# A change to a kernel

A Trainium2 kernel in raw Bass. Each change is traced through the code before it is run; then its result is given, and at the end why.

## The inputs

From the reference program:

~~~python
kernel_name = 'mk_adj_preln_d2_adj_512_bb5bd6'
~~~

The reference program's inputs, by name, type and shape:

~~~text
x: float32 [64, 256, 512]
adj: float32 [64, 256, 256]
L0_gnn_Wq_w: float32 [512, 512]
L0_gnn_Wq_b: float32 [512]
L0_gnn_Wk_w: float32 [512, 512]
L0_gnn_Wk_b: float32 [512]
L0_gnn_Wv_w: float32 [512, 512]
L0_gnn_Wv_b: float32 [512]
L1_gnn_W: float32 [512, 512]
L1_gnn_b: float32 [512]
~~~

## The kernel

This version passes the check below. Parts that the changes do not touch are left out, as marked.

~~~python
import concourse.bass as bass
from concourse import mybir
from contextlib import ExitStack
B, N, D = 64, 256, 512
P = 128
NT = N // P
DC = D // P
HD = D // 2
EPS = 1e-5
def gnn_program(nc, x, adj, wq, bq, wk, bk, wv, bv, w, b, out):
    fp32, f32r = mybir.dt.float32, mybir.dt.float32r
    ALU, ACT, AX = mybir.AluOpType, mybir.ActivationFunctionType, mybir.AxisListType
    ctx = ExitStack()
    with ctx:
        def sb(name, shape, dt=fp32):
            return ctx.enter_context(nc.sbuf_tensor(name, shape, dt))
        def sem(name):
            return ctx.enter_context(nc.semaphore(name))
        def sems(name, n=2):
            return [sem(f"{name}{k}") for k in range(n)]
        m_hi, m_lo = sb("m_hi", [P, DC, D], f32r), sb("m_lo", [P, DC, D], f32r)
        wvt_hi, wvt_lo = sb("wvt_hi", [P, DC, D], f32r), sb("wvt_lo", [P, DC, D], f32r)
# ... lines 23 to 27 left out
        ident = sb("ident", [P, P])
        eye = sb("eye", [P, NT, N])
        ones = sb("ones", [P, P])
        minus_half = sb("minus_half", [P, NT])
        bq_col, bk_col = sb("bq_col", [P, DC]), sb("bk_col", [P, DC])
        c_part, u_part, bb_part, bb_out = sb("c_part", [P, D]), sb("u_part", [P, D]), sb("bb_part", [P, 1]), sb("bb_out", [P, DC])
        x_in = sb("x_in", [P, NT, D])
        adj_in = sb("adj_in", [P, NT, N])
        adj_blocks = sb("adj_blocks", [P, NT, N])
        h = sb("h", [P, NT, D])
        h_dram = nc.dram_tensor("h_scratch", (N, D), fp32, kind="Internal").ap()
        h_blocks, ht = sb("h_blocks", [P, DC, N]), sb("ht", [P, DC, N])
        ht_hi, ht_lo = sb("ht_hi", [P, DC, N], f32r), sb("ht_lo", [P, DC, N], f32r)
        g_hi, g_lo = sb("g_hi", [P, DC, N], f32r), sb("g_lo", [P, DC, N], f32r)
        adjt = sb("adjt", [P, NT, N])
        e = sb("e", [P, NT, N])
        p = sb("p", [P, NT, N])
# ... lines 45 to 56 left out
        adj_kept = w_in[:, 0, :].rearrange("p (t n) -> p t n", t=NT)
        unused_h = w_in[:, 1:1 + NT, :]
        unused_a = w_in[:, 3, :].rearrange("p (t n) -> p t n", t=NT)
        st_x, st_1 = sb("st_x", [P, NT, 6]), sb("st_1", [P, NT, 6])
        mv_x, mv_1 = sb("mv_x", [P, NT, 2]), sb("mv_1", [P, NT, 2])
        ve_x, ve_1 = sb("ve_x", [P, NT]), sb("ve_1", [P, NT])
        rs_x, rs_1 = sb("rs_x", [P, NT]), sb("rs_1", [P, NT])
        sc_1 = sb("sc_1", [P, NT])
        nb_x, nb_1 = sb("nb_x", [P, NT]), sb("nb_1", [P, NT])
        vk = sb("vk", [P, NT])
        rsum, rsum1 = sb("rsum", [P, NT]), sb("rsum1", [P, NT])
        dn, d = sb("dn", [P, NT]), sb("d", [P, NT])
        rinv = sb("rinv", [P, NT])
        s_sum, sd = sb("s_sum", [P, NT]), sb("sd", [P, NT])
        ps = ctx.enter_context(nc.psum_tensor("ps", [P, 8, 512], fp32))
        G, Z, HT, V, O1, DR = 0, 2, 2, 4, 4, 7
        O = (6, 2)
        W_BANKS = (0, 1, 4, 5)
        C_BANK, U_BANK = 7, 6
        consts_ready, ident_ready = sem("consts_ready"), sem("ident_ready")
        ident_zero = sem("ident_zero")
        wqk_loaded, wv_loaded, w_loaded = sems("wqk_loaded", DC), sem("wv_loaded"), sem("w_loaded")
        columns_loaded, bias_rows_loaded = sem("columns_loaded"), sem("bias_rows_loaded")
        m_done, wvt_done = sem("m_done"), sem("wvt_done")
        m_hi_ready, m_lo_ready = sem("m_hi_ready"), sem("m_lo_ready")
        wvt_hi_ready, wvt_lo_ready = sem("wvt_hi_ready"), sem("wvt_lo_ready")
# ... lines 83 to 86 left out
        xb_loaded, h_stored, h_blocks_loaded = sem("xb_loaded"), sem("h_stored"), sem("h_blocks_loaded")
        ht_ready = sems("ht_ready")
        bn_x_done, mv_x_done, ve_x_done, rs_x_done, ln_x_ready = (
            sem("bn_x_done"), sem("mv_x_done"), sem("ve_x_done"), sem("rs_x_done"), sem("ln_x_ready"))
        bn_1_done, mv_1_done, ve_1_done, rs_1_done, sc_1_done, ln_1_ready = (
            sem("bn_1_done"), sem("mv_1_done"), sem("ve_1_done"), sem("rs_1_done"), sem("sc_1_done"),
            sem("ln_1_ready"))
        h_ready = sems("h_ready")
        rsum_ready, rsum1_ready, dn_ready, d_ready = (
            sem("rsum_ready"), sem("rsum1_ready"), sem("dn_ready"), sem("d_ready"))
        blocks_loaded, adjt_ready = sem("blocks_loaded"), sem("adjt_ready")
        dn_row_done = sem("dn_row_done")
        ht_done, ht_hi_ready, ht_lo_ready = sems("ht_done"), sems("ht_hi_ready"), sems("ht_lo_ready")
        vk_ready = sems("vk_ready")
        g_done, g_hi_ready, g_lo_ready = sems("g_done"), sems("g_hi_ready"), sems("g_lo_ready")
        v_done, v_hi_ready, v_lo_ready = sems("v_done"), sems("v_hi_ready"), sems("v_lo_ready")
        s_done, e_ready, p_ready = sems("s_done"), sems("e_ready"), sems("p_ready")
        p_hi_ready, p_lo_ready = sems("p_hi_ready"), sems("p_lo_ready")
        rinv_ready, o_done = sems("rinv_ready"), sems("o_done")
        xb_ready, x1_ready = sem("xb_ready"), sems("x1_ready")
        hat_hi_ready, hat_ready, hat_lo_ready = sem("hat_hi_ready"), sem("hat_ready"), sem("hat_lo_ready")
        h1_ready, h1_lo_ready = sems("h1_ready"), sems("h1_lo_ready")
        z_done, z_hi_ready, z_lo_ready = sems("z_done"), sems("z_hi_ready"), sems("z_lo_ready")
        s_sum_ready, sd_ready, x1b_ready = sem("s_sum_ready"), sem("sd_ready"), sems("x1b_ready")
        o1_done, y_ready = sems("o1_done"), sems("y_ready")
        block = ctx.enter_context(nc.Block())
        def load_blocks(sp, graph):
            rows = graph.rearrange("(i r t q j) -> q r t i j", i=N // 32, r=32, t=NT, q=P // 32, j=32)
            for q in range(P // 32):
                sp.dma_start(adj_blocks[q * 32:(q + 1) * 32].rearrange("r t (i j) -> r t i j", j=32),
                             rows[q]).then_inc(blocks_loaded, 16)
        def load_h_blocks(sp):
            rows = h_dram.rearrange("(g r) (c q j) -> q r c g j", r=32, c=DC, q=P // 32, j=32)
            for q in range(P // 32):
                sp.dma_start(h_blocks[q * 32:(q + 1) * 32].rearrange("r c (g j) -> r c g j", j=32),
                             rows[q]).then_inc(h_blocks_loaded, 16)
        def halves(row):
            return row.rearrange("p (a n) -> p a n", a=2)
        def steps(eng, step):
            step(0, prev=False, main=False, ahead=True)
            step(1, prev=False, main=True, ahead=True)
            step(2, prev=True, main=True, ahead=True, older=False)
            with eng.Fori(3, B - 1) as this:
                step(this, prev=True, main=True, ahead=True)
            step(B - 1, prev=True, main=True, ahead=True, second=False)
            step(B, prev=True, main=True, ahead=False, second=False)
            step(B + 1, prev=True, main=False, ahead=False, second=False)
        @block.sync
        def _(sp):
            for o in range(DC):
                sp.dma_start(wk_in[:, o, :], wk[o * P:(o + 1) * P, :]).then_inc(wqk_loaded[o], 16)
            sp.dma_start(x_in[:], x[0].rearrange("(t p) d -> p t d", p=P)).then_inc(x_loaded, 16)
            sp.dma_start(xb[:], x[0].rearrange("(t p) d -> p t d", p=P)).then_inc(xb_loaded, 16)
            sp.dma_start(adj_in[:], adj[0].rearrange("(t p) n -> p t n", p=P)).then_inc(adj_loaded, 16)
            load_blocks(sp, adj.rearrange("g n m -> (g n m)")[0:N * N])
            sp.dma_start(wv_in[:], wv.rearrange("(c p) d -> p c d", p=P)).then_inc(wv_loaded, 16)
            sp.dma_start(w_in[:], w.rearrange("(c p) d -> p c d", p=P)).then_inc(w_loaded, 16)
            adj_flat, x_flat = adj.rearrange("g n m -> (g n m)"), x.rearrange("g n d -> (g n d)")
            def step(this, prev, main, ahead, older=True, second=True):
                if main and ahead:
                    adj_next = adj_flat[bass.ds(sp.snap(this * (N * N)), N * N)]
                    sp.wait_ge(rsum_ready, this)
                    sp.dma_start(adj_in[:], adj_next.rearrange("(t p n) -> p t n", p=P, n=N)).then_inc(adj_loaded, 16)
                    sp.wait_ge(h_ready[0], this + 1)
                    sp.wait_ge(h_ready[1], this + 1)
                    if prev:
                        sp.wait_ge(h_blocks_loaded, (this - 1) * (16 * P // 32))
                    sp.dma_start(h_dram.rearrange("(t p) d -> p t d", p=P), h[:]).then_inc(h_stored, 16)
                if second:
                    x_second = x_flat[bass.ds(sp.snap((this + 1) * (N * D)), N * D)]
                    if not main:
                        sp.wait_ge(h_ready[0], this + 1)
                        sp.wait_ge(h_ready[1], this + 1)
                    sp.dma_start(x_in[:], x_second.rearrange("(t p d) -> p t d", p=P, d=D)).then_inc(x_loaded, 16)
                if main and prev:
                    x_this = x_flat[bass.ds(sp.snap((this - 1) * (N * D)), N * D)]
                    sp.wait_ge(x1_ready[0], this - 1)
                    sp.wait_ge(x1_ready[1], this - 1)
                    sp.dma_start(xb[:], x_this.rearrange("(t p d) -> p t d", p=P, d=D)).then_inc(xb_loaded, 16)
                if main and ahead:
                    sp.wait_ge(h_stored, this * 16)
                    if prev:
                        sp.wait_ge(ht_ready[1], this - 1)
                    load_h_blocks(sp)
                    sp.wait_ge(adjt_ready, this)
                    load_blocks(sp, adj_next)
                if prev:
                    for t in range(NT):
                        sp.wait_ge(y_ready[t], this - 1)
                        sp.dma_start(out[this - 2, t * P:(t + 1) * P, :], y[:, t, :]).then_inc(stored, 16)
            steps(sp, step)
            sp.wait_ge(stored, B * 16 * NT)
        @block.gpsimd
        def _(pool):
            pool.memset(ident[:], 0.0)
            pool.memset(eye[:], 0.0).then_inc(ident_zero, 1)
            pool.wait_ge(ident_zero, 1)
            pool.affine_select(out=ident[:], in_=ident[:], compare_op=ALU.not_equal, fill=1.0,
                               base=0, pattern=[[-1, P]], channel_multiplier=1).then_inc(ident_ready, 1)
            pool.affine_select(out=eye[:], in_=eye[:], compare_op=ALU.not_equal, fill=1.0, base=0,
                               pattern=[[P, NT], [-1, N]], channel_multiplier=1)
            pool.memset(minus_half[:], -0.5).then_inc(ident_ready, 1)
            pool.wait_ge(consts_ready, 1)
            pool.wait_ge(ident_ready, 2)
            def step(this, prev, main, ahead, older=True, second=True):
                if prev:
                    pool.wait_ge(adjt_ready, this - 1)
                    pool.wait_ge(p_lo_ready[1], this - 1)
                    if main:
                        pool.wait_ge(ht_lo_ready[1], this)
                    if older:
                        pool.wait_ge(z_done[1], this - 2)
                    pool.tensor_tensor(hat_hi[:], adjt[:], eye[:], ALU.add).then_inc(hat_hi_ready, 1)
                    pool.tensor_tensor(hat[:], adjt[:], eye[:], ALU.add).then_inc(hat_ready, 1)
                    pool.wait_ge(hat_ready, this - 1)
                    pool.tensor_tensor(hat_lo[:], hat[:], hat_hi[:].bitcast(fp32), ALU.subtract).then_inc(hat_lo_ready, 1)
                    pool.wait_ge(ve_1_done, this - 1)
                    pool.tensor_tensor(rs_1[:], ve_1[:], minus_half[:], ALU.pow).then_inc(rs_1_done, 1)
                if main:
                    if prev:
                        pool.wait_ge(d_ready, this - 1)
                    pool.wait_ge(rsum_ready, this)
                    pool.tensor_tensor(rsum1[:], rsum[:], ones[:, 0:NT], ALU.add).then_inc(rsum1_ready, 1)
                    pool.wait_ge(rsum1_ready, this)
                    pool.tensor_tensor(dn[:], rsum1[:], minus_half[:], ALU.pow).then_inc(dn_ready, 1)
                    if not prev:
                        pool.wait_ge(bias_rows_loaded, 32)
                    pool.wait_ge(xb_loaded, this * 16)
                    for t in range(NT):
                        last = pool.tensor_tensor(xb[:, t, :], xb[:, t, :], bv_row[:], ALU.add)
                    last.then_inc(xb_ready, 1)
                if ahead and not main:
                    pool.wait_ge(ve_x_done, this + 1)
                    pool.tensor_tensor(rs_x[:], ve_x[:], minus_half[:], ALU.pow).then_inc(rs_x_done, 1)
                if second:
                    pool.wait_ge(ve_x_done, this + 2)
                    pool.tensor_tensor(rs_x[:], ve_x[:], minus_half[:], ALU.pow).then_inc(rs_x_done, 1)
            steps(pool, step)
        @block.scalar
        def _(act):
# ... lines 227 to 230 left out
            for o in range(DC):
                act.dma_start(wq_in[:, o, :], wq[o * P:(o + 1) * P, :]).then_inc(wqk_loaded[o], 16)
            act.dma_start(bv_row[:], bv.partition_broadcast(P)).then_inc(bias_rows_loaded, 16)
            act.dma_start(b_row[:], b.partition_broadcast(P)).then_inc(bias_rows_loaded, 16)
            def m_high():
                for c in range(DC):
                    act.wait_ge(m_done, c + 1)
                    act.activation(m_hi[:, c, :], ps[:, W_BANKS[c], :], ACT.Copy).then_inc(m_hi_ready, 1)
            def wv_and_w_high():
                for c in range(DC):
                    act.wait_ge(wvt_done, c + 1)
                    act.activation(wvt_hi[:, c, :], ps[:, W_BANKS[c], :], ACT.Copy).then_inc(wvt_hi_ready, 1)
                act.wait_ge(w_loaded, 16)
                act.activation(w_hi[:], w_in[:], ACT.Copy).then_inc(w_hi_ready, 1)
            def value_high(t, this):
                act.wait_ge(v_done[t], this)
                act.activation(v_hi[:, t, :, 0:HD], halves(ps[:, V + t, :]), ACT.Copy).then_inc(v_hi_ready[t], 1)
            def layer_norm_x(this, prev):
                act.wait_ge(ln_x_ready, this + 1)
                if prev:
                    act.wait_ge(h_stored, (this - 1) * 16)
                for t in range(NT):
                    if prev:
                        act.wait_ge(vk_ready[t], this)
                    act.activation(h[:, t, :], x_in[:, t, :], ACT.Relu, scale=rs_x[:, t:t + 1],
                                   bias=nb_x[:, t:t + 1]).then_inc(h_ready[t], 1)
            def step(this, prev, main, ahead, older=True, second=True):
                if main and ahead:
                    layer_norm_x(this, prev)
                if prev:
                    act.wait_ge(ln_1_ready, this - 1)
                    for t in range(NT):
                        act.activation(h1[:, t, :], x1[:, t, :], ACT.Relu, scale=sc_1[:, t:t + 1],
                                       bias=nb_1[:, t:t + 1])
                        act.activation(h1_hi[:, t, :], x1[:, t, :], ACT.Relu, scale=sc_1[:, t:t + 1],
                                       bias=nb_1[:, t:t + 1]).then_inc(h1_ready[t], 1)
                if main:
# ... lines 268 to 273 left out
                                                  ACT.Identity, bias=u_col[:, m:m + 1])
                        last.then_inc(g_hi_ready[j], 1)
                if main:
                    value_high(0, this)
                    value_high(1, this)
                if ahead and not main:
                    layer_norm_x(this, prev)
                    m_high()
                if prev:
                    for j in range(2):
                        act.wait_ge(z_done[j], this - 1)
                        act.activation(z_hi[:, 2 * j:2 * j + 2, :].rearrange("p c n -> p (c n)"),
                                       ps[:, Z + j, :], ACT.Copy).then_inc(z_hi_ready[j], 1)
                if main:
                    for t in range(NT):
                        act.wait_ge(s_done[t], this)
                        act.wait_ge(vk_ready[t], this)
                        act.activation(e[:, t, :], ps[:, G + t, 0:N], ACT.Exp,
                                       bias=vk[:, t:t + 1]).then_inc(e_ready[t], 1)
                    for t in range(NT):
                        act.wait_ge(p_ready[t], this)
                        act.activation(p_hi[:, t, :], p[:, t, :], ACT.Copy).then_inc(p_hi_ready[t], 1)
                if main and ahead:
                    for j in range(2):
                        act.wait_ge(ht_ready[j], this)
                        act.activation(ht_hi[:, 2 * j:2 * j + 2, :].rearrange("p c n -> p (c n)"),
                                       ht[:, 2 * j:2 * j + 2, :].rearrange("p c n -> p (c n)"),
                                       ACT.Copy).then_inc(ht_hi_ready[j], 1)
                if ahead:
                    if not main:
                        for j in range(2):
                            act.wait_ge(ht_done[j], this + 1)
                            act.activation(ht_hi[:, 2 * j:2 * j + 2, :].rearrange("p c n -> p (c n)"),
                                           ps[:, HT + j, :], ACT.Copy).then_inc(ht_hi_ready[j], 1)
                        wv_and_w_high()
                    act.wait_ge(adj_loaded, (this + 1) * 16)
                    if main:
                        act.wait_ge(sd_ready, this)
                    else:
                        act.wait_ge(w_lo_ready, 1)
                    for t in range(NT):
                        last = act.activation(adj_kept[:, t, :], adj_in[:, t, :], ACT.Copy,
                                              accum_out=rsum[:, t:t + 1])
                    last.then_inc(rsum_ready, 1)
            steps(act, step)
        @block.vector
        def _(dve):
# ... lines 321 to 323 left out
            dve.tensor_scalar(v_lo[:, :, 0, HD:HD + 2], ones[:, 0:2 * NT].rearrange("p (t a) -> p t a", t=NT),
                              0.0, None, ALU.mult).then_inc(consts_ready, 1)
            dve.wait_ge(columns_loaded, 32)
            dve.tensor_tensor_reduce(out=bb_out[:], in0=bq_col[:], in1=bk_col[:], scale=1.0, scalar=0.0,
                                     op0=ALU.mult, op1=ALU.add, accum_out=bb_part[:]).then_inc(bb_part_ready, 1)
            for o in range(DC):
                dve.wait_ge(wqk_loaded[o], 32)
                if o == 0:
                    dve.tensor_scalar(c_part[:], wk_in[:, o, :], bq_col[:, o:o + 1], None, ALU.mult)
                    dve.tensor_scalar(u_part[:], wq_in[:, o, :], bk_col[:, o:o + 1], None,
                                      ALU.mult).then_inc(parts_ready, 1)
                else:
                    dve.wait_ge(parts_ready, o)
                    dve.scalar_tensor_tensor(c_part[:], wk_in[:, o, :], bq_col[:, o:o + 1], c_part[:],
                                             ALU.mult, ALU.add)
                    dve.scalar_tensor_tensor(u_part[:], wq_in[:, o, :], bk_col[:, o:o + 1], u_part[:],
                                             ALU.mult, ALU.add).then_inc(parts_ready, 1)
            def m_low():
                for c in range(DC):
                    dve.wait_ge(m_hi_ready, c + 1)
                    dve.tensor_tensor(m_lo[:, c, :], ps[:, W_BANKS[c], :], m_hi[:, c, :].bitcast(fp32),
                                      ALU.subtract).then_inc(m_lo_ready, 1)
            def bias_products():
                dve.wait_ge(c_done, 1)
                dve.tensor_copy(c_row[:], ps[:, C_BANK, :]).then_inc(c_ready, 1)
                dve.wait_ge(u_done, 1)
                dve.tensor_copy(u_col[:], ps[:, U_BANK, 0:DC])
                dve.tensor_copy(bb_col[:], ps[:, U_BANK, DC:DC + 1]).then_inc(u_ready, 1)
                dve.wait_ge(c_ready, 1)
                dve.wait_ge(u_ready, 1)
            def wv_and_w_low():
                for c in range(DC):
                    dve.wait_ge(wvt_hi_ready, c + 1)
                    dve.tensor_tensor(wvt_lo[:, c, :], ps[:, W_BANKS[c], :], wvt_hi[:, c, :].bitcast(fp32),
                                      ALU.subtract).then_inc(wvt_lo_ready, 1)
                dve.wait_ge(w_hi_ready, 1)
                dve.tensor_tensor(w_lo[:], w_in[:], w_hi[:].bitcast(fp32), ALU.subtract).then_inc(w_lo_ready, 1)
                dve.wait_ge(w_lo_ready, 1)
            def score_bias(this):
                for t in range(NT):
                    dve.wait_ge(h_ready[t], this)
                    dve.tensor_tensor_reduce(out=unused_h[:, t, :], in0=h[:, t, :], in1=c_row[:], scale=1.0,
                                             scalar=bb_col[:, 0:1], op0=ALU.mult, op1=ALU.add,
                                             accum_out=vk[:, t:t + 1]).then_inc(vk_ready[t], 1)
            def value_low(t, this):
                dve.wait_ge(v_hi_ready[t], this)
                dve.tensor_tensor(v_lo[:, t, :, 0:HD], halves(ps[:, V + t, :]), v_hi[:, t, :, 0:HD].bitcast(fp32),
                                  ALU.subtract).then_inc(v_lo_ready[t], 1)
            def statistics(graph, first=None, second=None):
# ... lines 373 to 383 left out
                dve.tensor_scalar(ve_x[:], mv_x[:, :, 1], EPS, None, ALU.add).then_inc(ve_x_done, 1)
                if second:
                    second()
                dve.wait_ge(rs_x_done, graph)
                dve.scalar_tensor_tensor(nb_x[:], mv_x[:, :, 0], -1.0, rs_x[:], ALU.mult,
                                         ALU.mult).then_inc(ln_x_ready, 1)
            def transpose_h(this, prev):
                dve.wait_ge(h_blocks_loaded, this * (16 * P // 32))
                for j in range(2):
                    dve.wait_ge(ht_hi_ready[j], this)
                    dve.wait_ge(ht_lo_ready[j], this)
                    dve.transpose(ht[:, 2 * j:2 * j + 2, :].rearrange("p c n -> p (c n)"),
                                  h_blocks[:, 2 * j:2 * j + 2, :].rearrange("p c n -> p (c n)")).then_inc(ht_ready[j], 1)
            def transpose_adjacency(this, prev):
                dve.wait_ge(blocks_loaded, this * (16 * P // 32))
                if prev:
                    dve.wait_ge(hat_ready, this - 1)
                    dve.wait_ge(p_ready[1], this - 1)
                dve.transpose(adjt[:].rearrange("p t n -> p (t n)"),
                              adj_blocks[:].rearrange("p t n -> p (t n)")).then_inc(adjt_ready, 1)
            def step(this, prev, main, ahead, older=True, second=True):
                if prev:
                    dve.wait_ge(xb_ready, this - 1)
                    for t in range(NT):
                        dve.wait_ge(o_done[t], this - 1)
                        dve.reciprocal(rinv[:, t:t + 1], ps[:, O[t], HD:HD + 1]).then_inc(rinv_ready[t], 1)
                        dve.wait_ge(rinv_ready[t], this - 1)
                        dve.scalar_tensor_tensor(halves(x1[:, t, :]), ps[:, O[t]:O[t] + 2, 0:HD], rinv[:, t:t + 1],
                                                 halves(xb[:, t, :]), ALU.mult, ALU.add).then_inc(x1_ready[t], 1)
                    for t in range(NT):
                        dve.wait_ge(x1_ready[t], this - 1)
                        last = dve.bn_stats(st_1[:, t, :], x1[:, t, :])
                    last.then_inc(bn_1_done, 1)
                    if older:
                        dve.wait_ge(y_ready[1], this - 2)
                    dve.wait_ge(dn_ready, this - 1)
                    dve.wait_ge(bn_1_done, this - 1)
                    dve.tensor_copy(d[:], dn[:]).then_inc(d_ready, 1)
                    for t in range(NT):
                        last = dve.bn_aggr(mv_1[:, t, :], st_1[:, t, :])
# ... lines 424 to 428 left out
                    dve.wait_ge(d_ready, this - 1)
                    dve.wait_ge(rs_1_done, this - 1)
                    dve.tensor_tensor(sc_1[:], rs_1[:], d[:], ALU.mult).then_inc(sc_1_done, 1)
                    dve.wait_ge(sc_1_done, this - 1)
                    dve.scalar_tensor_tensor(nb_1[:], mv_1[:, :, 0], -1.0, sc_1[:], ALU.mult,
                                             ALU.mult).then_inc(ln_1_ready, 1)
                    for t in range(NT):
                        dve.wait_ge(h1_ready[t], this - 1)
                        dve.tensor_tensor(h1_lo[:, t, :], h1[:, t, :], h1_hi[:, t, :].bitcast(fp32),
                                          ALU.subtract).then_inc(h1_lo_ready[t], 1)
                if main and not prev:
                    transpose_adjacency(this, prev)
                if main:
                    for j in range(2):
                        dve.wait_ge(g_hi_ready[j], this)
                        for m in range(2 * j, 2 * j + 2):
                            last = dve.scalar_tensor_tensor(
                                g_lo[:, m, :], ps[:, G + j, m % 2 * N:m % 2 * N + N], u_col[:, m:m + 1],
                                g_hi[:, m, :].bitcast(fp32), ALU.add, ALU.subtract)
                        last.then_inc(g_lo_ready[j], 1)
                if ahead and not main:
                    statistics(this + 1)
                    m_low()
                if second and main:
                    statistics(this + 2, lambda: value_low(0, this), lambda: value_low(1, this))
                elif main:
                    value_low(0, this)
                    value_low(1, this)
                if main and ahead:
                    transpose_h(this, prev)
                if prev:
                    for j in range(2):
                        dve.wait_ge(z_hi_ready[j], this - 1)
                        dve.tensor_tensor(z_lo[:, 2 * j:2 * j + 2, :].rearrange("p c n -> p (c n)"),
                                          ps[:, Z + j, :],
                                          z_hi[:, 2 * j:2 * j + 2, :].rearrange("p c n -> p (c n)").bitcast(fp32),
                                          ALU.subtract).then_inc(z_lo_ready[j], 1)
                    for t in range(NT):
                        dve.scalar_tensor_tensor(x1b[:, t, :], b_row[:], sd[:, t:t + 1], x1[:, t, :],
                                                 ALU.mult, ALU.add).then_inc(x1b_ready[t], 1)
                if main:
                    dve.wait_ge(dn_row_done, this)
                    if prev:
                        dve.wait_ge(x1b_ready[1], this - 1)
                    for t in range(NT):
                        last = dve.tensor_tensor_reduce(
                            out=unused_a[:, t, :], in0=adj_kept[:, t, :], in1=ps[:, DR, 0:N], scale=1.0,
                            scalar=dn[:, t:t + 1], op0=ALU.mult, op1=ALU.add, accum_out=s_sum[:, t:t + 1])
                    last.then_inc(s_sum_ready, 1)
                    dve.wait_ge(s_sum_ready, this)
                    dve.tensor_tensor(sd[:], s_sum[:], dn[:], ALU.mult).then_inc(sd_ready, 1)
                    dve.wait_ge(adjt_ready, this)
                    for t in range(NT):
                        dve.wait_ge(e_ready[t], this)
                        dve.tensor_tensor(p[:, t, :], e[:, t, :], adjt[:, t, :], ALU.mult).then_inc(p_ready[t], 1)
                if main and ahead:
                    score_bias(this + 1)
                if main:
                    for t in range(NT):
                        dve.wait_ge(p_hi_ready[t], this)
                        dve.tensor_tensor(p_lo[:, t, :], p[:, t, :], p_hi[:, t, :].bitcast(fp32),
                                          ALU.subtract).then_inc(p_lo_ready[t], 1)
                if ahead:
                    for j in range(2):
                        dve.wait_ge(ht_hi_ready[j], this + 1)
                        dve.tensor_tensor(ht_lo[:, 2 * j:2 * j + 2, :].rearrange("p c n -> p (c n)"),
                                          ht[:, 2 * j:2 * j + 2, :].rearrange("p c n -> p (c n)") if main
                                          else ps[:, HT + j, :],
                                          ht_hi[:, 2 * j:2 * j + 2, :].rearrange("p c n -> p (c n)").bitcast(fp32),
                                          ALU.subtract).then_inc(ht_lo_ready[j], 1)
                    if not main:
                        bias_products()
                        wv_and_w_low()
                        score_bias(this + 1)
                        statistics(this + 2)
                if prev:
                    if older:
                        dve.wait_ge(stored, (this - 2) * (16 * NT))
                    for t in range(NT):
                        dve.wait_ge(o1_done[t], this - 1)
                        dve.wait_ge(x1b_ready[t], this - 1)
                        dve.scalar_tensor_tensor(y[:, t, :], ps[:, O1 + t, :], d[:, t:t + 1], x1b[:, t, :],
                                                 ALU.mult, ALU.add).then_inc(y_ready[t], 1)
            steps(dve, step)
        @block.tensor
        def _(pe):
            def product(dst, chunks, a, cols, b):
                (a_hi, a_lo), (b_hi, b_lo) = a, b
                for c in range(chunks):
                    pe.matmul(dst, a_hi[:, c, cols], b_hi[:, c, :], start=(c == 0), stop=False)
                    pe.matmul(dst, a_hi[:, c, cols], b_lo[:, c, :], start=False, stop=False)
                    last = pe.matmul(dst, a_lo[:, c, cols], b_hi[:, c, :], start=False, stop=(c == chunks - 1))
                return last
            def m_product():
                for o in range(DC):
                    pe.wait_ge(wqk_loaded[o], 32)
                    for c in range(DC):
                        last = pe.matmul(ps[:, W_BANKS[c], :], wk_in[:, o, c * P:(c + 1) * P], wq_in[:, o, :],
                                         start=(o == 0), stop=(o == DC - 1))
                        if o == DC - 1:
                            last.then_inc(m_done, 1)
            def bias_and_wv_products():
                pe.wait_ge(parts_ready, DC)
                pe.wait_ge(bb_part_ready, 1)
                pe.matmul(ps[:, C_BANK, :], ones[:], c_part[:], start=True, stop=True).then_inc(c_done, 1)
                for m in range(DC):
                    pe.matmul(ps[:, U_BANK, m:m + 1], u_part[:, m * P:(m + 1) * P], ones[:, 0:1],
                              start=True, stop=True)
                pe.matmul(ps[:, U_BANK, DC:DC + 1], ones[:], bb_part[:], start=True, stop=True).then_inc(u_done, 1)
                pe.wait_ge(wv_loaded, 16)
                for c in range(DC):
                    pe.wait_ge(m_lo_ready, c + 1)
                    for o in range(DC):
                        last = pe.transpose(ps[:, W_BANKS[c], o * P:(o + 1) * P], wv_in[:, o, c * P:(c + 1) * P],
                                            ident[:])
                    last.then_inc(wvt_done, 1)
                pe.wait_ge(wvt_lo_ready, 2)
            def step(this, prev, main, ahead, older=True, second=True):
                if main:
                    pe.wait_ge(ht_lo_ready[0], this)
                    pe.wait_ge(ht_lo_ready[1], this)
                    for m in range(DC):
                        cols = slice(m * P, (m + 1) * P)
# ... lines 552 to 567 left out
                        cols = slice(m * P, (m + 1) * P)
                        last = product(ps[:, Z + m // 2, m % 2 * N:m % 2 * N + N], NT,
                                       (h1_hi, h1_lo), cols, (hat_hi, hat_lo))
                        if m % 2:
                            last.then_inc(z_done[m // 2], 1)
                if main:
                    pe.wait_ge(dn_ready, this)
                    if prev:
                        pe.wait_ge(x1_ready[0], this - 1)
                    for t in range(NT):
                        last = pe.transpose(ps[:, DR, t * P:(t + 1) * P], dn[:, t:t + 1].to_broadcast([P, P]), ident[:])
                    last.then_inc(dn_row_done, 1)
                    pe.wait_ge(g_lo_ready[1], this)
                    for t in range(NT):
                        cols = slice(t * P, (t + 1) * P)
                        product(ps[:, G + t, 0:N], DC,
                                (g_hi, g_lo), cols, (ht_hi, ht_lo)).then_inc(s_done[t], 1)
                if ahead and not main:
                    m_product()
                    pe.wait_ge(ident_ready, 1)
                    pe.wait_ge(h_ready[0], this + 1)
                    pe.wait_ge(h_ready[1], this + 1)
                    for c in range(DC):
                        for t in range(NT):
                            last = pe.transpose(ps[:, HT + c // 2, c % 2 * N + t * P:c % 2 * N + (t + 1) * P],
                                                h[:, t, c * P:(c + 1) * P], ident[:])
                        if c % 2:
                            last.then_inc(ht_done[c // 2], 1)
                    bias_and_wv_products()
                if prev:
                    pe.wait_ge(w_lo_ready, 1)
                    pe.wait_ge(z_lo_ready[0], this - 1)
                    pe.wait_ge(z_lo_ready[1], this - 1)
                    for t in range(NT):
                        if main:
                            pe.wait_ge(v_lo_ready[t], this)
                        cols = slice(t * P, (t + 1) * P)
                        product(ps[:, O1 + t, :], DC,
                                (z_hi, z_lo), cols, (w_hi, w_lo)).then_inc(o1_done[t], 1)
                if main:
                    pe.wait_ge(p_lo_ready[1], this)
                    if not prev:
                        pe.wait_ge(consts_ready, 2)
                    pe.wait_ge(v_lo_ready[1], this)
                    pe.wait_ge(s_sum_ready, this)
                    for t in range(NT):
                        cols = slice(t * P, (t + 1) * P)
                        for a, width in enumerate((HD + 2, HD)):
                            last = product(ps[:, O[t] + a, 0:width], NT, (p_hi, p_lo), cols,
                                           (v_hi[:, :, a, 0:width], v_lo[:, :, a, 0:width]))
                        last.then_inc(o_done[t], 1)
            steps(pe, step)
_INS = ["x", "adj", "L0_gnn_Wq_w", "L0_gnn_Wq_b", "L0_gnn_Wk_w", "L0_gnn_Wk_b", "L0_gnn_Wv_w", "L0_gnn_Wv_b",
        "L1_gnn_W", "L1_gnn_b"]
def kernel(**inputs):
# ... lines 623 to 628 left out
    for name in _INS:
        a = _np.ascontiguousarray(inputs[name])
        arrays[f"in_{name}_dram"] = a
        args.append(nc.dram_tensor(f"in_{name}_dram", a.shape, _mybir.dt.from_np(a.dtype), kind="ExternalInput").ap())
    out = nc.dram_tensor("out_dram", (B, N, D), _mybir.dt.float32, kind="ExternalOutput").ap()
# ... lines 634 to 637 left out
~~~

## The check

Each version is built for the chip and then run in the instruction-level simulator with its race detector on. The run must end, and the outputs must be finite and agree with the reference within bounds. A version can fail by a data race, a semaphore race, a deadlock, NaN or inf, wrong values, a read of memory that it has not written, or a refusal by the build. The simulator fills memory that was never written with NaN and refuses most reads of bytes that still belong to an earlier tile.

## Change 1, to the kernel above

~~~diff
--- before.py
+++ after.py
@@ -34,6 +34,9 @@
         x_in = sb("x_in", [P, NT, D])
         adj_in = sb("adj_in", [P, NT, N])
         adj_blocks = sb("adj_blocks", [P, NT, N])
+        dn_row = sb("dn_row", [P, N])
+        dn_wide, dn_turned = sb("dn_wide", [P, 32]), sb("dn_turned", [P, 32])
+        dn_dram = nc.dram_tensor("dn_scratch", (NT, P // 32, 32), fp32, kind="Internal").ap()
         h = sb("h", [P, NT, D])
         h_dram = nc.dram_tensor("h_scratch", (N, D), fp32, kind="Internal").ap()
         h_blocks, ht = sb("h_blocks", [P, DC, N]), sb("ht", [P, DC, N])
@@ -65,11 +68,11 @@
         nb_x, nb_1 = sb("nb_x", [P, NT]), sb("nb_1", [P, NT])
         vk = sb("vk", [P, NT])
         rsum, rsum1 = sb("rsum", [P, NT]), sb("rsum1", [P, NT])
-        dn, d = sb("dn", [P, NT]), sb("d", [P, NT])
+        dn, d = dn_wide[:, 0:NT], sb("d", [P, NT])
         rinv = sb("rinv", [P, NT])
         s_sum, sd = sb("s_sum", [P, NT]), sb("sd", [P, NT])
         ps = ctx.enter_context(nc.psum_tensor("ps", [P, 8, 512], fp32))
-        G, Z, HT, V, O1, DR = 0, 2, 2, 4, 4, 7
+        G, Z, HT, V, O1 = 0, 2, 2, 4, 4
         O = (6, 2)
         W_BANKS = (0, 1, 4, 5)
         C_BANK, U_BANK = 7, 6
@@ -95,7 +98,7 @@
         rsum_ready, rsum1_ready, dn_ready, d_ready = (
             sem("rsum_ready"), sem("rsum1_ready"), sem("dn_ready"), sem("d_ready"))
         blocks_loaded, adjt_ready = sem("blocks_loaded"), sem("adjt_ready")
-        dn_row_done = sem("dn_row_done")
+        dn_turned_ready, dn_stored, dn_row_loaded = sem("dn_turned_ready"), sem("dn_stored"), sem("dn_row_loaded")
         ht_done, ht_hi_ready, ht_lo_ready = sems("ht_done"), sems("ht_hi_ready"), sems("ht_lo_ready")
         vk_ready = sems("vk_ready")
         g_done, g_hi_ready, g_lo_ready = sems("g_done"), sems("g_hi_ready"), sems("g_lo_ready")
@@ -147,14 +150,15 @@
                     adj_next = adj_flat[bass.ds(sp.snap(this * (N * N)), N * N)]
                     sp.wait_ge(rsum_ready, this)
                     sp.dma_start(adj_in[:], adj_next.rearrange("(t p n) -> p t n", p=P, n=N)).then_inc(adj_loaded, 16)
+                if prev and ahead:
                     sp.wait_ge(h_ready[0], this + 1)
                     sp.wait_ge(h_ready[1], this + 1)
-                    if prev:
-                        sp.wait_ge(h_blocks_loaded, (this - 1) * (16 * P // 32))
+                    if older:
+                        sp.wait_ge(h_blocks_loaded, (this - 2) * (16 * P // 32))
                     sp.dma_start(h_dram.rearrange("(t p) d -> p t d", p=P), h[:]).then_inc(h_stored, 16)
                 if second:
                     x_second = x_flat[bass.ds(sp.snap((this + 1) * (N * D)), N * D)]
-                    if not main:
+                    if not prev:
                         sp.wait_ge(h_ready[0], this + 1)
                         sp.wait_ge(h_ready[1], this + 1)
                     sp.dma_start(x_in[:], x_second.rearrange("(t p d) -> p t d", p=P, d=D)).then_inc(x_loaded, 16)
@@ -163,13 +167,25 @@
                     sp.wait_ge(x1_ready[0], this - 1)
                     sp.wait_ge(x1_ready[1], this - 1)
                     sp.dma_start(xb[:], x_this.rearrange("(t p d) -> p t d", p=P, d=D)).then_inc(xb_loaded, 16)
+                if prev and ahead:
+                    sp.wait_ge(h_stored, (this - 1) * 16)
+                    if older:
+                        sp.wait_ge(ht_ready[1], this - 2)
+                    load_h_blocks(sp)
                 if main and ahead:
-                    sp.wait_ge(h_stored, this * 16)
-                    if prev:
-                        sp.wait_ge(ht_ready[1], this - 1)
-                    load_h_blocks(sp)
                     sp.wait_ge(adjt_ready, this)
                     load_blocks(sp, adj_next)
+                if main:
+                    sp.wait_ge(dn_turned_ready, this)
+                    if prev:
+                        sp.wait_ge(dn_row_loaded, (this - 1) * 16)
+                    for t in range(NT):
+                        sp.dma_start(dn_dram[t], dn_turned[t::32, :]).then_inc(dn_stored, 16)
+                    sp.wait_ge(dn_stored, this * (16 * NT))
+                    if prev:
+                        sp.wait_ge(s_sum_ready, this - 1)
+                    sp.dma_start(dn_row[:], dn_dram.rearrange("t q c -> (t q c)").partition_broadcast(P)).then_inc(
+                        dn_row_loaded, 16)
                 if prev:
                     for t in range(NT):
                         sp.wait_ge(y_ready[t], this - 1)
@@ -178,6 +194,7 @@
             sp.wait_ge(stored, B * 16 * NT)
         @block.gpsimd
         def _(pool):
+            pool.memset(dn_wide[:], 0.0)
             pool.memset(ident[:], 0.0)
             pool.memset(eye[:], 0.0).then_inc(ident_zero, 1)
             pool.wait_ge(ident_zero, 1)
@@ -205,6 +222,7 @@
                 if main:
                     if prev:
                         pool.wait_ge(d_ready, this - 1)
+                        pool.wait_ge(dn_turned_ready, this - 1)
                     pool.wait_ge(rsum_ready, this)
                     pool.tensor_tensor(rsum1[:], rsum[:], ones[:, 0:NT], ALU.add).then_inc(rsum1_ready, 1)
                     pool.wait_ge(rsum1_ready, this)
@@ -245,10 +263,10 @@
             def value_high(t, this):
                 act.wait_ge(v_done[t], this)
                 act.activation(v_hi[:, t, :, 0:HD], halves(ps[:, V + t, :]), ACT.Copy).then_inc(v_hi_ready[t], 1)
-            def layer_norm_x(this, prev):
+            def layer_norm_x(this, prev, older):
                 act.wait_ge(ln_x_ready, this + 1)
-                if prev:
-                    act.wait_ge(h_stored, (this - 1) * 16)
+                if prev and older:
+                    act.wait_ge(h_stored, (this - 2) * 16)
                 for t in range(NT):
                     if prev:
                         act.wait_ge(vk_ready[t], this)
@@ -256,7 +274,7 @@
                                    bias=nb_x[:, t:t + 1]).then_inc(h_ready[t], 1)
             def step(this, prev, main, ahead, older=True, second=True):
                 if main and ahead:
-                    layer_norm_x(this, prev)
+                    layer_norm_x(this, prev, older)
                 if prev:
                     act.wait_ge(ln_1_ready, this - 1)
                     for t in range(NT):
@@ -277,7 +295,7 @@
                     value_high(0, this)
                     value_high(1, this)
                 if ahead and not main:
-                    layer_norm_x(this, prev)
+                    layer_norm_x(this, prev, older)
                     m_high()
                 if prev:
                     for j in range(2):
@@ -293,18 +311,19 @@
                     for t in range(NT):
                         act.wait_ge(p_ready[t], this)
                         act.activation(p_hi[:, t, :], p[:, t, :], ACT.Copy).then_inc(p_hi_ready[t], 1)
-                if main and ahead:
+                if prev and ahead:
                     for j in range(2):
-                        act.wait_ge(ht_ready[j], this)
+                        act.wait_ge(ht_ready[j], this - 1)
                         act.activation(ht_hi[:, 2 * j:2 * j + 2, :].rearrange("p c n -> p (c n)"),
                                        ht[:, 2 * j:2 * j + 2, :].rearrange("p c n -> p (c n)"),
                                        ACT.Copy).then_inc(ht_hi_ready[j], 1)
                 if ahead:
-                    if not main:
+                    if not prev:
                         for j in range(2):
                             act.wait_ge(ht_done[j], this + 1)
                             act.activation(ht_hi[:, 2 * j:2 * j + 2, :].rearrange("p c n -> p (c n)"),
                                            ps[:, HT + j, :], ACT.Copy).then_inc(ht_hi_ready[j], 1)
+                    if not main:
                         wv_and_w_high()
                     act.wait_ge(adj_loaded, (this + 1) * 16)
                     if main:
@@ -387,8 +406,8 @@
                 dve.wait_ge(rs_x_done, graph)
                 dve.scalar_tensor_tensor(nb_x[:], mv_x[:, :, 0], -1.0, rs_x[:], ALU.mult,
                                          ALU.mult).then_inc(ln_x_ready, 1)
-            def transpose_h(this, prev):
-                dve.wait_ge(h_blocks_loaded, this * (16 * P // 32))
+            def transpose_h(this):
+                dve.wait_ge(h_blocks_loaded, (this - 1) * (16 * P // 32))
                 for j in range(2):
                     dve.wait_ge(ht_hi_ready[j], this)
                     dve.wait_ge(ht_lo_ready[j], this)
@@ -438,6 +457,11 @@
                                           ALU.subtract).then_inc(h1_lo_ready[t], 1)
                 if main and not prev:
                     transpose_adjacency(this, prev)
+                if main:
+                    dve.wait_ge(dn_ready, this)
+                    if prev:
+                        dve.wait_ge(dn_stored, (this - 1) * (16 * NT))
+                    dve.transpose(dn_turned[:], dn_wide[:]).then_inc(dn_turned_ready, 1)
                 if main:
                     for j in range(2):
                         dve.wait_ge(g_hi_ready[j], this)
@@ -454,8 +478,8 @@
                 elif main:
                     value_low(0, this)
                     value_low(1, this)
-                if main and ahead:
-                    transpose_h(this, prev)
+                if prev and ahead:
+                    transpose_h(this)
                 if prev:
                     for j in range(2):
                         dve.wait_ge(z_hi_ready[j], this - 1)
@@ -467,12 +491,12 @@
                         dve.scalar_tensor_tensor(x1b[:, t, :], b_row[:], sd[:, t:t + 1], x1[:, t, :],
                                                  ALU.mult, ALU.add).then_inc(x1b_ready[t], 1)
                 if main:
-                    dve.wait_ge(dn_row_done, this)
+                    dve.wait_ge(dn_row_loaded, this * 16)
                     if prev:
                         dve.wait_ge(x1b_ready[1], this - 1)
                     for t in range(NT):
                         last = dve.tensor_tensor_reduce(
-                            out=unused_a[:, t, :], in0=adj_kept[:, t, :], in1=ps[:, DR, 0:N], scale=1.0,
+                            out=unused_a[:, t, :], in0=adj_kept[:, t, :], in1=dn_row[:], scale=1.0,
                             scalar=dn[:, t:t + 1], op0=ALU.mult, op1=ALU.add, accum_out=s_sum[:, t:t + 1])
                     last.then_inc(s_sum_ready, 1)
                     dve.wait_ge(s_sum_ready, this)
@@ -492,7 +516,7 @@
                     for j in range(2):
                         dve.wait_ge(ht_hi_ready[j], this + 1)
                         dve.tensor_tensor(ht_lo[:, 2 * j:2 * j + 2, :].rearrange("p c n -> p (c n)"),
-                                          ht[:, 2 * j:2 * j + 2, :].rearrange("p c n -> p (c n)") if main
+                                          ht[:, 2 * j:2 * j + 2, :].rearrange("p c n -> p (c n)") if prev
                                           else ps[:, HT + j, :],
                                           ht_hi[:, 2 * j:2 * j + 2, :].rearrange("p c n -> p (c n)").bitcast(fp32),
                                           ALU.subtract).then_inc(ht_lo_ready[j], 1)
@@ -571,20 +595,15 @@
                         if m % 2:
                             last.then_inc(z_done[m // 2], 1)
                 if main:
-                    pe.wait_ge(dn_ready, this)
-                    if prev:
-                        pe.wait_ge(x1_ready[0], this - 1)
-                    for t in range(NT):
-                        last = pe.transpose(ps[:, DR, t * P:(t + 1) * P], dn[:, t:t + 1].to_broadcast([P, P]), ident[:])
-                    last.then_inc(dn_row_done, 1)
                     pe.wait_ge(g_lo_ready[1], this)
                     for t in range(NT):
                         cols = slice(t * P, (t + 1) * P)
                         product(ps[:, G + t, 0:N], DC,
                                 (g_hi, g_lo), cols, (ht_hi, ht_lo)).then_inc(s_done[t], 1)
-                if ahead and not main:
-                    m_product()
-                    pe.wait_ge(ident_ready, 1)
+                if ahead and not prev:
+                    if not main:
+                        m_product()
+                        pe.wait_ge(ident_ready, 1)
                     pe.wait_ge(h_ready[0], this + 1)
                     pe.wait_ge(h_ready[1], this + 1)
                     for c in range(DC):
@@ -593,7 +612,8 @@
                                                 h[:, t, c * P:(c + 1) * P], ident[:])
                         if c % 2:
                             last.then_inc(ht_done[c // 2], 1)
-                    bias_and_wv_products()
+                    if not main:
+                        bias_and_wv_products()
                 if prev:
                     pe.wait_ge(w_lo_ready, 1)
                     pe.wait_ge(z_lo_ready[0], this - 1)
@@ -609,7 +629,8 @@
                     if not prev:
                         pe.wait_ge(consts_ready, 2)
                     pe.wait_ge(v_lo_ready[1], this)
-                    pe.wait_ge(s_sum_ready, this)
+                    if prev:
+                        pe.wait_ge(x1_ready[0], this - 1)
                     for t in range(NT):
                         cols = slice(t * P, (t + 1) * P)
                         for a, width in enumerate((HD + 2, HD)):
~~~

### Trace

1. The hunks, in order.
- New SBUF `dn_row`, `dn_wide`, `dn_turned` and DRAM `dn_scratch` of shape (2, 4, 32).
- `dn` becomes `dn_wide[:, 0:NT]`, and `DR` (bank 7) goes.
- `dn_row_done` is replaced by `dn_turned_ready`, `dn_stored`, `dn_row_loaded`.
- sync: the h store and `load_h_blocks` now need `prev and ahead`, with counts down by one. The `x_in` guard becomes `not prev`. The dn store and broadcast are added.
- gpsimd: `memset(dn_wide)` and a `dn_turned_ready` wait.
- scalar: `layer_norm_x` takes `older`. `ht_hi` comes from PSUM banks 2 and 3 at steps 0 and 1, and from `ht` afterwards.
- vector: `transpose_h` is only for `prev`. The dn transpose is added, the reduction reads `dn_row`, and `ht_lo` reads `ps` when not `prev`.
- tensor: the dn transposes go, and h transposes also run at step 1. Before O, the `s_sum_ready` wait becomes `x1_ready[0]` under `prev`.

2. Layout of the dn row. The vector transpose works in 32×32 blocks, so `dn_turned[32q+t, j] = dn_wide[32q+j, t]`. `dn_turned[t::32, :]` takes partitions t, 32+t, 64+t, 96+t, giving a 4×32 piece for `dn_dram[t]`. Flattened "(t q c)", element t·128+32q+j holds dn for node t·128+32q+j, the same row as before. The partition step sits in dim 0, so the access is legal.

3. Who writes columns 2 to 31 of `dn_wide`? `pool.memset(dn_wide[:], 0.0)` does, before the memset that raises `ident_zero`, for which the pool waits. The vector transpose follows `dn_ready`, which comes later on the pool. No unwritten byte is read.

4. Reuse of the dn buffers. At step 1, `dn_turned_ready` 1 leads to two stores, then `dn_stored` 32, then a load to `dn_row_loaded` 16. At step 2 the vector waits `dn_stored` 32 before rewriting `dn_turned`. Sync waits `dn_row_loaded` 16 before rewriting the scratch and `s_sum_ready` 1 before rewriting `dn_row`. The pool waits `d_ready` 1 and `dn_turned_ready` 1 before rewriting dn. At step 64 the targets are 64·32 and 64·16, with every earlier DMA counted. The two stores share a semaphore but only the full sum is awaited, so partial counts cannot satisfy it.

5. Counts on the h path. The first store is at step 2: `h_stored` 16 = (2−1)·16. Block loads give 64, and `transpose_h(2)` waits (2−1)·64. `ht_ready` reaches 1 and ACT waits `this - 1` = 1. At step 3 the store waits `h_blocks_loaded` 64, the load waits `ht_ready[1]` 1, and `layer_norm_x` waits `h_stored` 16. At step 63 they are 62·16, 62·64 and 62. All consistent.

6. Is h of graph 2 overwritten at step 2 while the PE still transposes it? ACT at step 1 waits `ht_done[j]` ≥ `this + 1` = 2 for both j, and its step 2 writes follow. `vk_ready[t]` ≥ 2 covers the vector's read. The `x_in` reload at step 1 waits `h_ready` 2 for both t, while later steps have those waits in the `prev and ahead` block. Closed.

7. Could the new sync waits form a cycle? At step n sync waits `dn_turned_ready` n. The vector raises it before its g_lo work, needing `dn_ready` n and the previous stores only. The dn row loads without any y store of step n, and y comes at the vector's end of step. The printed waits contain no cycle; the unseen lines 424 to 428 are not needed for this direction.

8. PSUM at step 1. `HT = 2` occupies banks 2 and 3, and `O = (6, 2)` puts O[1] also in banks 2 and 3. PE order at step 1 (prev=False, main=True, ahead=True) is: the omitted G and V part, S into banks 0 and 1, h transposes into banks 2 and 3 with `ht_done` reaching 2, then O. In the passing version the transposes ran only at step 0, and the step 1 start `pe.wait_ge(ht_lo_ready[0], this)` and `[1]` held back later writes until the banks had been read.

9. What frees banks 2 and 3 between those transposes and O[1] at step 1? The waits after the transposes are `p_lo_ready[1]` 1, `consts_ready` 2 and `v_lo_ready[1]` 1. `x1_ready[0]` is skipped because prev is False. `bias_and_wv_products()` is skipped because main is True.
The readers are ACT's `act.activation(ht_hi..., ps[:, HT + j, :], ACT.Copy)` and the vector's `ht_lo` with `else ps[:, HT + j, :]`, since prev is False.

10. Does `p_lo_ready[1]` cover those readers? The vector's step 1 order is p, `score_bias(2)`, p_lo for t=0 and 1 (raising `p_lo_ready`), and only then the loop waiting `ht_hi_ready[j]` ≥ 2 and reading banks 2 and 3. So the increment precedes the read. ACT reads HT after issuing `p_hi` for t=1; `p_lo_ready[1]` needs only that p_hi. `v_lo_ready[1]` is earlier on the vector, and `consts_ready` belongs to setup. None implies that either HT reader finished.

11. Consequence. The PE may do O[0] in banks 6 and 7 (2 halves × 2 chunks × 3 matmuls = 12), then O[1] with `start=True` into bank 2 columns 0 to 257 and bank 3 columns 0 to 255. Meanwhile ACT and the vector may still be reading the transposed h of graph 2 there. A fast reader could win in time, but nothing orders it: the next PE wait for `ht_lo_ready` 2 is at the start of step 2, after O[1]. The Trainium skill's PSUM page says that a TensorE write and a ScalarE or VectorE access to one bank and quadrant at once is a collision, and asks that it be guarded by semaphore per bank.

12. Remaining places. Removing `s_sum_ready` before O is harmless for bank 7, as the reduction now reads SBUF. For steps 2 and later, `x1_ready[0]` ≥ this−1 protects banks 6 and 7 from the previous read. From step 2, `ht_hi` and `ht_lo` read SBUF, so the bank 2 and 3 conflict is limited to step 1. The `ht_hi` overwrite at step 1 follows `s_done[t]` 1, so S has finished with it.

13. Weighing. The dn round trip and the shifted counts hold. The one fault is at step 1: O[1] writes banks 2 and 3 with no order against the HT reads by ACT and the vector. The missing order exists on every schedule, while wrong values would depend on timing. The forecast is a data race reported in PSUM banks 2 and 3, early in the run.

Verdict before the run: it fails with a data race (chance of passing: 4 in 100).

### Result

The version failed with a data race.

~~~text
PsumBankConflict: PSUM bank conflict (core 0): PE WRITE(ps) and the earlier Activation READ(ps) both use PSUM bank 2, partitions 0-31, and nothing orders them: the earlier instruction is Activation instruction #36 and engine PE is only synchronized with Activation instructions through #35.
Prior Instruction I-442 : ACT Activation wait:S[ht_done0]>=2 out=[dt.float32r@ht_hi_set:[[1024, 128], [1, 512]]] in=[dt.float32@ps_set+1024:[[4096, 128], [1, 512]], 0, 1, 0] func=ActivationFunctionType.Copy  update:S[ht_hi_ready0]++1
Current Instruction I-1376 :  PE Matmult out=[dt.float32@ps_set+1024:[[4096, 128], [1, 258]]] in=[dt.float32r@v_hi_set:[[1032, 128], [1, 258]], dt.float32r@p_hi_set+128:[[512, 128], [1, 128]]] start_tensor_calc=True stop_tensor_calc=False tile_size=(128, 128) tile_position=(0, 0) 
~~~

## Trying a fix

Steps 9 to 11 found it: PE's 258-column matmul I-1376 is O[1] in bank 2, Activation's #36, I-442, waiting `ht_done0` 2, the `ht_hi` copy. Before O, PE must await `ht_lo_ready` 2 for both j, which covers both readers.

~~~diff
--- before.py
+++ after.py
@@ -629,4 +629,6 @@
                     if not prev:
                         pe.wait_ge(consts_ready, 2)
+                        pe.wait_ge(ht_lo_ready[0], this + 1)
+                        pe.wait_ge(ht_lo_ready[1], this + 1)
                     pe.wait_ge(v_lo_ready[1], this)
                     if prev:
~~~

Each `ht_lo` follows `ht_hi_ready[j]` 2, so its increment is ordered after both reads of bank 2 + j. Those readers need only the transposes, `p_hi` and the step 1 vector work, none of which needs O, so no cycle appears. Count 2 is right, as step 0 gives 1, and later increments come from the same engine. What remains is a second fault, hidden by the early stop, perhaps touching left-out lines; the shifted counts and the dn round trip appear sound. Chance of passing: 87 in 100.

The patched version passed the check.

The pass confirms that the two waits order I-1376 after both readers of banks 2 and 3; the patched version was not run on a chip. The patch cures the fault. "Before O, PE must await" is too wide: O[0] writes banks 6 and 7, so only t=1 needs the order. The patch gives up O[0]'s overlap with those reads at step 1, and the waits could stand inside the loop, before t=1.

## Why change 1 failed

The rule is from the Trainium skill's PSUM page: two engines on one bank and quadrant at once is `PSUM_COLLISION`, with wrong reads. Before the change, the only h transposes into those banks ran at step 0, and the `ht_lo_ready` waits at the start of step 1 protected them. Nothing prevents the overlap on a chip, and a late reader would also find O data in place of h, though no chip was run.

The trace in hindsight. The forecast was right, and by the reported cause. Steps 8 to 11 decided it, and they hold: shared banks 2 and 3, the skipped `x1_ready[0]`, and `p_lo_ready[1]` raised before the vector's HT reads. Recounted: 2 halves × 2 chunks × 3 = 12 matmuls, width HD + 2 = 258, block loads 4 × 16 = 64, step 63 counts 62·16 and 62·64.

Step 7 overstates one point against the printed code. From step 2 on, the dn transpose does not need `dn_ready` n and the previous stores only: it stands in the vector queue behind the `if prev:` block, with its waits for `xb_ready`, `o_done`, `rs_1_done` and `h1_ready`. Sync also waits `adjt_ready` n before the dn stores, and no printed vector line raises that count from step 2 on, so step 7 did rest on left-out lines.

The patched version adds two waits to change 1 and leaves the rest of it, so its pass agrees with steps 2 to 6 and with step 7's conclusion that there is no cycle. The trace named no second fault, and the run of the patched version showed none.

To carry over. When a PSUM evacuation is extended to another pipeline step, list the later writers of those banks, in that step and after it, and find for each a wait that follows every reader, on each engine that reads; test the first trips, where `if prev:` drops waits.
